# A change to a kernel

A Trainium2 kernel in Tile for eight cores. Each change is traced through the code before it is run; then its result is given, and at the end why.

## The inputs

From the reference program:

~~~python
kernel_name = 'mk_adaln_d1_jaxref_r8_7e01bd'
~~~

The reference program's inputs, by name, type and shape, before any split over the cores:

~~~text
L0_attn_x: bfloat16 [16, 256, 256]
L0_attn_w_qkv: bfloat16 [768, 256]
L0_attn_b_qkv: bfloat16 [768]
L0_attn_w_o: bfloat16 [256, 256]
L0_attn_b_o: bfloat16 [256]
L0_ffn_router_w: bfloat16 [8, 256]
L0_ffn_gate_w: bfloat16 [8, 512, 256]
L0_ffn_up_w: bfloat16 [8, 512, 256]
L0_ffn_down_w: bfloat16 [8, 256, 512]
L0_c: bfloat16 [16, 256]
L0_wmod: bfloat16 [256, 1536]
~~~

## The kernel

This version passes the check below. Parts that the changes do not touch are left out, as marked.

~~~python
from concourse import mybir
from concourse.kernels.custom_comms.operand import get_peer_info
from concourse.libnrt import PhysicalAddress
from concourse.replica_groups import logical_to_physical_core_id
from concourse.masks import make_identity, make_upper_triangular
BF = mybir.dt.bfloat16
F32 = mybir.dt.float32
I32 = mybir.dt.int32
EN = mybir.EngineType
ACT = mybir.ActivationFunctionType
ALU = mybir.AluOpType
X = mybir.AxisListType.X
P = 128
E = 8
def input_shard_spec():
    rows = ("core_a", "core_b", "hbm")
    return {"L0_attn_x": (rows, None, None), "L0_c": (rows, None)}
def kernel(tc, ins, outs):
    nc = tc.nc
    V, S, G, T, SY = nc.vector, nc.scalar, nc.gpsimd, nc.tensor, nc.sync
    x, c = ins["L0_attn_x"], ins["L0_c"]
    wqkv, bqkv = ins["L0_attn_w_qkv"], ins["L0_attn_b_qkv"]
# ... lines 23 to 31 left out
    ):
        def ps(tag, dt=F32):
            return pp.tile([P, 512 if dt == F32 else 1024], dt, name=f"ps{tag}" + ("" if dt == F32 else "h"), tag=tag, bufs={"A": 4, "B": 2, "C": 2}[tag])
        x_sb = cp.tile([P, 4, 256], BF, name="x_sb")
        xv = x[:, :, :].rearrange("b (n p) d -> p (b n) d", p=P)
        SY.dma_start(out=x_sb[:, 0:2, :], in_=xv[:, 0:2, :])
        cT = cp.tile([P, 2, 2], BF, name="cT")
        S.dma_start(out=cT[:].rearrange("p b k -> p (b k)"), in_=c[:, :].rearrange("b (k p) -> p (b k)", p=P), allow_slow_non_contiguous=True)
        wm = [cp.tile([P, 2, 512], BF, name=f"wm{i}") for i in range(3)]
        wmv = wmod[:, :].rearrange("(k p) m -> p k m", p=P)
        S.dma_start(out=wm[0][:], in_=wmv[:, :, 0:512])
        SY.dma_start(out=x_sb[:, 2:4, :], in_=xv[:, 2:4, :])
        S.preload_act_table(ACT.Silu)
        wT = cp.tile([P, 2, 768], BF, name="wT")
        SY.dma_start_transpose(out=wT[:], in_=wqkv[:, :])
        rows = cp.tile([8, P], BF, name="rows")
        G.dma_start(out=rows[0:6, :], in_=bqkv[:].rearrange("(n p) -> n p", p=P))
        G.dma_start(out=rows[6:8, :], in_=bo[:].rearrange("(n p) -> n p", p=P))
        rw_n = cp.tile([8, 256], BF, name="rw_n")
        SY.dma_start(out=rw_n[:], in_=rw[:, :])
        wo_n = cp.tile([P, 2, 256], BF, name="wo_n")
# ... lines 53 to 56 left out
        for e in range(E):
            for lst, nm, src, shp in ((gT, "g", gw, [P, 2, 512]), (uT, "u", uw, [P, 2, 512]), (dT, "d", dw, [P, 4, 256])):
                t = cp.tile(shp, BF, name=f"{nm}T{e}")
                SY.dma_start_transpose(out=t[:], in_=src[e])
                lst.append(t)
        dz = cp.tile([P, 512], BF, name="dz")
        V.memset(dz[:], 0.0)
        def warm(dst, n):
            for _ in range(n):
                T.matmul(dst, lhsT=dz[:, 0:P], rhs=dz[:, 0 : dst.free_size()], start=True, stop=True, skip_group_check=True)
        pz = ps("B")
        warm(pz[:], 7)
        mhalf = cp.tile([P, 4], F32, name="mhalf")
        V.memset(mhalf[:], -0.5)
        ident = cp.tile([P, P], BF, name="ident")
        make_identity(nc, ident[:])
        upper = cp.tile([P, P], BF, name="upper")
        make_upper_triangular(nc, upper[:])
        slot = cp.tile([P, 1], F32, name="slot")
        sl32 = cp.tile([P, 1], I32, name="sl32")
        G.iota(sl32[:], [[1, 1]], base=1, channel_multiplier=1)
        io32 = cp.tile([P, P], I32, name="io32")
        G.iota(io32[:], [[1, P]], base=1, channel_multiplier=0)
        vp = [cp.tile([P, 2, 16, 17], BF, name=f"vp{b}") for b in range(2)]
        for b in range(2):
            V.memset(vp[b][:, :, :, 16:17], 1.0)
        onesq = cp.tile([P, P], BF, name="onesq")
        iota1 = cp.tile([P, P], BF, name="iota1")
        tri = cp.tile([P, 8, 8], F32, name="tri")
        half = cp.tile([P, 2], F32, name="half")
        iv = ident[:].rearrange("p (j n r) -> p n j r", n=2, r=16)
        V.memset(tri[:], 0.0)
        mone = cp.tile([P, 1], F32, name="mone")
        V.memset(mone[:], -1.0)
        V.memset(onesq[:], 1.0)
        eps = cp.tile([P, 1], F32, name="eps")
        V.memset(eps[:], 1e-5)
        hm = cp.tile([P, 2, 4], F32, name="hm")
        def half_masks():
            for n in range(2):
                V.tensor_reduce(hm[:, n, :], iv[:, n], X, ALU.add)
            V.tensor_reduce(half[:], hm[:], X, ALU.add)
        for e in range(1, 8):
            V.memset(tri[:, e, 0:e], 1e-30)
        scf = cp.tile([P, 2, 2], F32, name="scf")
        sch = cp.tile([P, 2, 2], BF, name="sch")
        scl = cp.tile([P, 2, 2], BF, name="scl")
# ... lines 104 to 106 left out
        def mod_part(i, tag):
            pm = ps(tag)
            for m in range(4):
                for n, (k, sc) in enumerate(parts):
                    T.matmul(pm[:, 2 * m : 2 * m + 2], lhsT=wm[i][:, k, 128 * m : 128 * m + 128], rhs=sc[:, :, k], start=n == 0, stop=n == 3)
            return pm
        def mod_copy(i, pm):
            md = cp.tile([P, 2, 2, 2], F32, name=f"mod{i}")
            V.tensor_copy(md[:], pm[:, 0:8].rearrange("p (w k b) -> p w k b", w=2, k=2))
            return md[:, 0], md[:, 1]
        c1 = cp.tile([P, 2, 2], F32, name="c1")
        gab = cp.tile([P, 2, 2, 2], F32, name="gab")
        gaa = cp.tile([P, 2, 2, 2], F32, name="gaa")
        gas = cp.tile([P, 2, 2, 2], F32, name="gas")
        ga = gab[:, 0]
        bcol = cp.tile([P, 4, 2, 2], F32, name="bcol")
        brow = cp.tile([16, P], F32, name="brow")
        bdram = nc.dram_tensor("brow_dram", [16 * P], F32)
        ident32 = cp.tile([P, P], F32, name="ident32")
        bc = cp.tile([P, 4, 2, 256], F32, name="bc")
        def mod_rest(mod1, mod2):
            (ga_r, sb), (cb, gb_r) = mod1, mod2
            for i, src in enumerate((ga_r, gb_r)):
                V.scalar_tensor_tensor(gaa[:, i], src, -1.0, src, ALU.mult, ALU.max)
                V.tensor_scalar(gas[:, i], src, 0.0, 2.0, ALU.is_ge, ALU.mult)
            V.tensor_scalar(gaa[:], gaa[:], 0.25, None, ALU.max)
            V.scalar_tensor_tensor(gab[:], gas[:], -1.0, gaa[:], ALU.add, ALU.mult)
        def mod_cols(mod1, mod2):
            sb, cb = mod1[1], mod2[0]
            dst = [bcol[:, n].rearrange("p b k -> p k b") for n in range(4)]
            V.tensor_scalar(dst[0], cb, 1.0, None, ALU.add)
            V.tensor_copy(dst[1], sb)
            mod_rest(mod1, mod2)
            V.tensor_copy(dst[2], gab[:, 1])
            V.reciprocal(dst[3], gab[:, 1])
        def mod_rows():
            pr = ps("C")
            T.transpose(pr[0:16, 0:P], bcol[:].rearrange("p n b k -> p (n b k)"), ident32[:])
            V.tensor_copy(brow[:], pr[0:16, 0:P])
            scale_wo(0)
            G.dma_start(out=bdram[:].rearrange("(r p) -> r p", p=P), in_=brow[:])
            scale_wo(1)
            G.dma_start(out=bc[:].rearrange("p n b d -> p (n b d)"), in_=bdram[:].partition_broadcast(P))
        cols = cp.tile([P, 8], BF, name="cols")
        kb = cp.tile([P, 2], F32, name="kb")
        qb = cp.tile([P, 2], F32, name="qb")
        bog = cp.tile([P, 2, 2], BF, name="bog")
        rT = cp.tile([P, 2, 8], BF, name="rT")
        woT = [cp.tile([P, 2, 256], BF, name=f"woT{b}") for b in range(2)]
        def bias_columns():
            pt = ps("C", BF)
            T.transpose(pt[:, 0:8], rows[:], ident[0:8, 0:8])
            V.tensor_copy(cols[:], pt[:, 0:8])
            V.tensor_copy(qb[:], cols[:, 0:2])
            V.tensor_copy(kb[:], cols[:, 2:4])
        wogs = [cp.tile([P, 2, 256], BF, name=f"wog{b}") for b in range(2)]
        def scale_wo(b):
            for k in range(2):
                G.tensor_scalar(wogs[b][:, k, :], wo_n[:, k, :], ga[:, k, b : b + 1], None, ALU.mult)
        def out_weights_a(b):
            wog = wogs[b]
            pt = ps("C", BF)
            for t in range(2):
                for k in range(2):
                    T.transpose(pt[:, 256 * t + 128 * k : 256 * t + 128 * k + 128], wog[:, k, 128 * t : 128 * t + 128], ident[:])
            V.tensor_copy(woT[b][:], pt[:, 0:512].rearrange("p (t e) -> p t e", t=2))
        def out_weights_b():
            pb = ps("C")
# ... lines 175 to 178 left out
            bg = wp.tile([P, 2, 2], F32, name="bg")
            V.tensor_tensor(bg[:], ga, cols[:, 6:8].unsqueeze(2).to_broadcast([P, 2, 2]), ALU.mult)
            V.tensor_tensor(bog[:], bg[:], pb[:, 0:4].rearrange("p (m b) -> p m b", m=2), ALU.add)
            pr = ps("C", BF)
# ... lines 183 to 185 left out
        def rstd(mv, n, nm):
            rs = wp.tile([P, n], F32, name=f"rs{nm}")
            V.tensor_scalar(rs[:], mv[:, :, 1], 1e-5, None, ALU.add)
            G.tensor_tensor(rs[:], rs[:], mhalf[:, 0:n], ALU.pow)
            return rs
        hT = cp.tile([P, 2, 2, 256], BF, name="hT")
        mv1 = cp.tile([P, 4, 2], F32, name="mv1")
        hn1 = [cp.tile([P, 2, 256], BF, name=f"hn1{b}") for b in range(2)]
        rs1 = cp.tile([P, 4], F32, name="rs1")
        def norm1(b):
            st = wp.tile([P, 2, 6], F32, name="st1")
            two = slice(2 * b, 2 * b + 2)
            for i in range(2):
                V.bn_stats(st[:, i, :], x_sb[:, 2 * b + i, :])
            for i in range(2):
                V.bn_aggr(mv1[:, 2 * b + i, :], st[:, i, :])
            V.tensor_scalar(rs1[:, two], mv1[:, two, 1], 1e-5, None, ALU.add)
            G.tensor_tensor(rs1[:, two], rs1[:, two], mhalf[:, 0:2], ALU.pow)
        def center1(n):
            V.tensor_scalar(hn1[n // 2][:, n % 2, :], x_sb[:, n, :], mv1[:, n, 0:1], rs1[:, n : n + 1], ALU.subtract, ALU.mult)
        def modulate1(b):
            pts = [ps("C", BF) for k in range(2)]
            for k, pt in enumerate(pts):
                for i in range(2):
                    T.transpose(pt[:, 128 * i : 128 * i + 128], hn1[b][:, i, 128 * k : 128 * k + 128], ident[:])
            for k, pt in enumerate(pts):
                if b == 0 and k == 0:
                    S.activation(hT[:, k, b, :], pt[:, 0:256], ACT.Identity, bias=sa[:, k, b : b + 1], scale=c1[:, k, b : b + 1])
                else:
                    V.tensor_scalar(hT[:, k, b, :], pt[:, 0:256], c1[:, k, b : b + 1], sa[:, k, b : b + 1], ALU.mult, ALU.add)
        qT = cp.tile([P, 2, 2, 2, 256], BF, name="qT")
        kT = cp.tile([P, 2, 2, 256], BF, name="kT")
        def proj_qk(t, b, tags):
            pk = ps(tags[0])
            pq = ps(tags[1]) if len(tags) > 1 else pk
            o = 0 if len(tags) > 1 else 256
            for w, dst in ((1, pk[:, 0:256]), (0, pq[:, o : o + 256])):
                for k in range(2):
                    T.matmul(dst, lhsT=wT[:, k, 256 * w + 128 * t : 256 * w + 128 * t + 128], rhs=hT[:, k, b, :], start=k == 0, stop=k == 1)
            if len(tags) > 1:
                S.activation(kT[:, t, b, :], pk[:, 0:256], ACT.Identity, bias=kb[:, t : t + 1])
            else:
                V.tensor_scalar(kT[:, t, b, :], pk[:, 0:256], kb[:, t : t + 1], None, ALU.add)
            for n in range(2):
                V.tensor_scalar(qT[:, n, t, b, :], pq[:, o : o + 256], qb[:, t : t + 1], half[:, n : n + 1], ALU.add, ALU.mult)
        def proj_v(b):
            pv = ps("C")
            for i in range(2):
                for k in range(2):
                    T.matmul(pv[:, 256 * i : 256 * i + 256], lhsT=hT[:, k, b, 128 * i : 128 * i + 128], rhs=wT[:, k, 512:768], start=k == 0, stop=k == 1)
            V.tensor_copy(vp[b][:, :, :, 0:16], pv[:].rearrange("p (i h r) -> p i h r", i=2, r=16))
        class Group:
            pass
        order = [8 * t + 4 * jj + 2 * j + n for t in range(2) for jj in range(2) for n in range(2) for j in range(2)]
        def scores(G_):
            G_.p = {}
            for o in range(0, 16, 2):
                heads = order[o : o + 2]
                scs = [ps("A") for h in heads]
                for kt in range(2):
                    for h, sc in zip(heads, scs):
                        t, j, n = h // 8, h % 8 // 2, h % 2
                        r = slice(32 * j, 32 * j + 32)
                        T.matmul(sc[:, 256 * kt : 256 * kt + 256], lhsT=kT[r, t, G_.g, 128 * kt : 128 * kt + 128], rhs=qT[r, n, t, G_.g, :], start=True, stop=True)
                for h, sc in zip(heads, scs):
                    G_.p[h] = wp.tile([P, 2, 2, P], BF, name="pT", tag=f"pT{h}", bufs=1)
                    S.activation(G_.p[h][:], sc[:].rearrange("p (k i q) -> p k i q", i=2, k=2), ACT.Exp, scale=0.25)
                yield
        def weigh(G_):
            G_.po = [ps("B") for b in range(2)]
            yield
            for o in range(0, 16, 2):
                for h in order[o : o + 2]:
                    for i in range(2):
                        for kt in range(2):
                            T.matmul(G_.po[i][:, 17 * h : 17 * h + 17], lhsT=G_.p[h][:, kt, i, :], rhs=vp[G_.g][:, kt, h, :], start=kt == 0, stop=kt == 1, skip_group_check=True)
                yield
        def chain(G_, slow=False):
# ... lines 264 to 267 left out
            def inputs(tag, last):
                po = ps(tag)
                for i in range(2):
                    T.matmul(po[:, 256 * i : 256 * i + 256], lhsT=ident[:], rhs=x_sb[:, 2 * g + i, :], start=i == 0, stop=False, skip_group_check=True)
                for i in range(2):
                    for k in range(2):
                        o = 256 * i + 128 * k
                        T.matmul(po[:, o : o + 128], lhsT=bog[:, k, g : g + 1].to_broadcast([P, P]), rhs=ident[:], start=False, stop=last, skip_group_check=True)
                return po
            def flip(dst, src):
                pt = ps("C", BF)
                ptv = pt[:, 0:512].rearrange("p (k q) -> p k q", k=2)
                for i in range(2):
                    for k in range(2):
                        T.transpose(ptv[:, k, 128 * i : 128 * i + 128], src(i, k), ident[:])
                evac(dst[:], ptv)
            G_.x1 = cp.tile([P, 2, 256], F32, name=f"x1{sfx}")
            po = inputs("C", not ahead)
            if not ahead:
                S.copy(G_.x1[:], po[:].rearrange("p (i d) -> p i d", i=2))
            yield
            on = wp.tile([P, 2, 16, 16], BF, name="on")
            G_.rc = cp.tile([P, 2, 16], F32, name=f"rc{sfx}")
            povs = [po[:, 0:272].rearrange("p (h r) -> p h r", r=17) for po in G_.po]
            for b, pov in enumerate(povs):
                V.reciprocal(G_.rc[:, b, :], pov[:, :, 16])
            for b, pov in enumerate(povs):
                V.tensor_tensor(on[:, b], pov[:, :, 0:16], G_.rc[:, b, :].unsqueeze(2).to_broadcast([P, 16, 16]), ALU.mult)
            yield
            oT = wp.tile([P, 2, 256], BF, name="oT")
            flip(oT, lambda i, k: on[:, i, 8 * k : 8 * k + 8, :])
            yield
            if not ahead:
                po = ps("B")
            for i in range(2):
                for k in range(2):
                    T.matmul(po[:, 256 * i : 256 * i + 256], lhsT=oT[:, k, 128 * i : 128 * i + 128], rhs=woT[g][:, k, :], start=not ahead and i == 0 and k == 0, stop=k == 1, skip_group_check=True)
            x1 = po[:].rearrange("p (i d) -> p i d", i=2)
            yield
            st = wp.tile([P, 2, 6], F32, name="st")
            mv = wp.tile([P, 2, 2], F32, name="mv")
            if not ahead:
                V.tensor_tensor(G_.x1[:], G_.x1[:], x1, ALU.add)
                x1 = G_.x1[:]
            for i in range(2):
                V.bn_stats(st[:, i, :], x1[:, i, :])
            for i in range(2):
                V.bn_aggr(mv[:, i, :], st[:, i, :])
            rs = rstd(mv, 2, "f")
            G_.x1_copy = lambda: S.copy(G_.x1[:], x1)
            if slow:
                G_.x1_copy()
            hc = wp.tile([P, 2, 256], F32, name="hc")
            h2 = cp.tile([P, 2, 256], BF, name=f"h2{sfx}")
            def center():
                for i in range(2):
                    V.scalar_tensor_tensor(hc[:, i, :], x1[:, i, :], mv[:, i, 0:1], c1b[:, g, :], ALU.subtract, ALU.mult)
            if ahead:
                center()
            yield
            if not ahead:
                center()
            for i in range(2):
                V.scalar_tensor_tensor(h2[:, i, :], hc[:, i, :], rs[:, i : i + 1], sbb[:, g, :], ALU.mult, ALU.add)
            yield
            G_.h2T = h2T = wp.tile([P, 2, 256], BF, name="h2T")
            flip(h2T, lambda i, k: h2[:, i, 128 * k : 128 * k + 128])
            yield
            pl = ps("C")
            for i in range(2):
                for k in range(2):
                    T.matmul(pl[:, 8 * i : 8 * i + 8], lhsT=h2T[:, k, 128 * i : 128 * i + 128], rhs=rT[:, k, :], start=k == 0, stop=k == 1)
            lg = pl[:, 0:16].rearrange("p (i e) -> p i e", i=2)
            yield
            mx = wp.tile([P, 2], F32, name="mx")
            pe = wp.tile([P, 2, 8], F32, name="pe")
            z = wp.tile([P, 2], F32, name="z")
            z9 = wp.tile([P, 2], F32, name="z9")
            q = wp.tile([P, 2, 8, 8], F32, name="cmpq")
            sx = wp.tile([P, 2, 8], F32, name="sx")
            mask = cp.tile([P, 2, 8], BF, name=f"mask{sfx}")
            w = cp.tile([P, 2, 8], F32, name=f"w{sfx}")
            sl = wp.tile([P, 2, 8], F32, name="sl")
# ... lines 351 to 353 left out
            si = wp.tile([P, 2, 8], F32, name="si")
# ... lines 355 to 374 left out
            pc = ps("C")
# ... lines 376 to 378 left out
                warm(ps("A")[:, 0:256], 4)
            V.reciprocal(z[:], z[:])
            G_.pw = cp.tile([P, 2, 8, 2], F32, name=f"pw{g}")
# ... lines 382 to 384 left out
            sel = wp.tile([P, 2, E, P], BF, name="sel")
            G_.hg = cp.tile([P, 2, E, P], BF, name=f"hg{g}")
            yield
            def select(e2, eng=V, n=2):
                for i in range(2):
                    for e in range(e2, e2 + n):
                        eng.tensor_scalar(sel[:, i, e, :], iota1[:], G_.pos[:, i, e : e + 1], None, ALU.is_equal)
            def gather(e2, evac, n=2):
                pg = ps("C")
                m = 128 * n
                for k in range(2):
                    for i in range(2):
                        T.matmul(pg[:, m * k : m * k + m], lhsT=h2[:, i, 128 * k : 128 * k + 128], rhs=sel[:, i, e2 : e2 + n, :], start=i == 0, stop=i == 1)
                evac(G_.hg[:, :, e2 : e2 + n, :], pg[:, 0 : 2 * m].rearrange("p (k e s) -> p k e s", k=2, e=n))
# ... lines 399 to 419 left out
        def spread(G_):
            G_.selT = cp.tile([P, E, 2, P], BF, name=f"selT{G_.g}")
            pt = ps("C")
            T.transpose(pt[0:32, 0:P], G_.pw[:].rearrange("p n e i -> p (n e i)"), ident32[:])
            row = wp.tile([32, P], BF, name="pwrow")
            S.copy(row[:], pt[0:32, 0:P])
            dram = nc.dram_tensor(f"pw_dram{G_.g}", [2, 16 * P], BF)
            SY.dma_start(out=dram[:, :].rearrange("n (r p) -> (n r) p", p=P), in_=row[:])
            wide = cp.tile([P, 2, E, 2, P], BF, name=f"pww{G_.g}")
            wv = wide[:].rearrange("p n e i q -> p n (e i q)")
            for o in range(0, 16 * P, 8 * P):
                for n in range(2):
                    SY.dma_start(out=wv[:, n, o : o + 8 * P], in_=dram[n, o : o + 8 * P].partition_broadcast(P))
            yield
            for o in range(0, E, 2):
                V.scalar_tensor_tensor(G_.selT[:, o : o + 2], wide[:, 0, o : o + 2], slot[:], wide[:, 1, o : o + 2], ALU.is_equal, ALU.mult)
                yield
        def ffn(gs):
            todo = [(G_, e) for G_ in gs for e in range(E)]
            hs, ys = {}, {}
            def up(n):
                G_, e = todo[n]
                pgu = []
                for wt in (gT[e], uT[e]):
                    pg = ps("A")
                    for m in range(4):
                        for k in range(2):
                            T.matmul(pg[:, 128 * m : 128 * m + 128], lhsT=wt[:, k, 128 * m : 128 * m + 128], rhs=G_.hg[:, k, e, :], start=k == 0, stop=k == 1)
                    pgu.append(pg)
                return pgu
            def glu(n, pgu):
                sg = wp.tile([P, 512], BF, name="sg", bufs=3)
                hs[n] = wp.tile([P, 512], BF, name="hh", bufs=3)
                S.activation(sg[:], pgu[0][:], ACT.Silu)
                V.tensor_tensor(hs[n][:], sg[:], pgu[1][:], ALU.mult)
            def down(n):
                G_, e = todo[n]
                po = ps("A")
                for m in range(4):
                    T.matmul(po[:, 0:256], lhsT=hs[n][:, 128 * m : 128 * m + 128], rhs=dT[e][:, m, :], start=m == 0, stop=m == 3)
                ys[n] = wp.tile([P, 256], BF, name="y", bufs=8)
                S.copy(ys[n][:], po[:, 0:256])
            def scatter(n):
                G_, e = todo[n]
                if e == 0 and not G_.g:
                    G_.acc = ps("B")
                for i in range(2):
                    T.matmul(G_.acc[:, 256 * i : 256 * i + 256], lhsT=G_.selT[:, e, i, :], rhs=ys[n][:], start=e == 0 and i == 0 and not G_.g, stop=e == E - 1, skip_group_check=True)
                if e == E - 1:
                    G_.out = [cp.tile([P, 256], BF, name=f"mine{G_.g}{i}") for i in range(2)]
                    fo = wp.tile([P, 2, 256], F32, name="fo")
                    accv = G_.acc[:].rearrange("p (i d) -> p i d", i=2)
                    for i in range(2):
                        if G_.g:
                            V.tensor_tensor(G_.out[i][:], accv[:, i], gbb[:, G_.g], ALU.mult)
                        else:
                            V.tensor_tensor(fo[:, i], accv[:, i], gbb[:, G_.g], ALU.mult)
                            V.tensor_tensor(G_.out[i][:], fo[:, i], G_.x1[:, i], ALU.add)
            def scatters():
                for n in range(len(todo)):
                    scatter(n)
                    yield
            def experts():
                for n in range(len(todo) + 1):
                    if n < len(todo):
                        pgu = up(n)
                    yield
                    if n < len(todo):
                        glu(n, pgu)
                    yield
                    if n >= 1:
                        down(n - 1)
                    yield
            return experts(), scatters()
        flag = cp.tile([1, 16], F32, name="flag")
        flags = cp.tile([1, 8, 16], F32, name="flags")
        low = cp.tile([1, 1], F32, name="low")
        lowi = cp.tile([1, 1], I32, name="lowi")
        def guard(G_):
            ok = wp.tile([P, 2, 16], F32, name="ok")
            mn = wp.tile([P, 2], F32, name="mn")
            mb = wp.tile([P, 1], BF, name="mb")
            V.tensor_scalar(ok[:], G_.rc[:], 1e30, None, ALU.is_le)
            V.scalar_tensor_tensor(ok[:], G_.rc[:], 1e-30, ok[:], ALU.is_ge, ALU.mult)
            V.tensor_reduce(mn[:, 0:1], ok[:].rearrange("p i h -> p (i h)"), X, ALU.min)
            V.tensor_reduce(mn[:, 1:2], G_.pw[:, 0].rearrange("p e i -> p (e i)"), X, ALU.max)
            V.scalar_tensor_tensor(mb[:], mn[:, 1:2], 128.0, mn[:, 0:1], ALU.is_le, ALU.mult)
            yield
            pf = ps("C")
            T.matmul(pf[0:1, 0:1], lhsT=mb[:], rhs=onesq[:, 0:1], start=True, stop=True)
            V.tensor_copy(flag[:, 8 * G_.g : 8 * G_.g + 8], pf[0:1, 0:1].to_broadcast([1, 8]))
            yield
        def share():
            with tc.collective(replica_groups=[list(range(8))], shared_outs=[flags[:]], sems=1) as cc:
                (recv,) = cc.sems
                inc = cc.remote_dma_broadcast_einops(flags[:], flag[:], remote_sem=recv, repeat="R p f -> S p R f")
                cc.wait_inc(recv, inc, acquire=[flags[:]])
            yield
        def decide(gs):
            V.tensor_reduce(low[:], flags[:].rearrange("p r f -> p (r f)"), X, ALU.min)
            V.tensor_copy(lowi[:], low[:])
            v = nc.values_load(lowi[:], engines=[EN.PE, EN.Activation, EN.DVE, EN.Pool], min_val=0, max_val=128, skip_runtime_bounds_check_because="only compared with a constant")
            with tc.If(v < 128):
                for G_ in gs:
                    safe(G_)
                    send_again(G_)
        def safe(G_):
            F_ = Group()
            g = F_.g = G_.g
            F_.po = [ps("A") for b in range(2)]
            S.preload_act_table(ACT.Exp)
            for i in range(2):
                for h in range(16):
                    t, j, n = h // 8, h % 8 // 2, h % 2
                    r = slice(32 * j, 32 * j + 32)
                    sc = ps("A")
                    T.matmul(sc[:, 0:256], lhsT=qT[r, n, t, g, 128 * i : 128 * i + 128], rhs=kT[r, t, g, :], start=True, stop=True)
                    mx = wp.tile([P, 1], F32, name="smx")
                    V.tensor_reduce(mx[:], sc[:, 0:256], X, ALU.max)
                    V.tensor_scalar(mx[:], mx[:], -0.25, None, ALU.mult)
                    p_ = wp.tile([P, 256], BF, name="sp")
                    S.activation(p_[:], sc[:, 0:256], ACT.Exp, scale=0.25, bias=mx[:])
                    pt = ps("C", BF)
                    for kt in range(2):
                        T.transpose(pt[:, 128 * kt : 128 * kt + 128], p_[:, 128 * kt : 128 * kt + 128], ident[:])
                    pT = wp.tile([P, 256], BF, name="spT")
                    V.tensor_copy(pT[:], pt[:, 0:256])
                    for kt in range(2):
                        T.matmul(F_.po[i][:, 17 * h : 17 * h + 17], lhsT=pT[:, 128 * kt : 128 * kt + 128], rhs=vp[g][:, kt, h, :], start=kt == 0, stop=kt == 1, skip_group_check=True)
            ch = chain(F_, slow=True)
            for _ in range(10):
                next(ch)
            V.reciprocal(F_.z[:], F_.z[:])
            V.tensor_tensor(F_.w[:], F_.pe[:], F_.z[:].unsqueeze(2).to_broadcast([P, 2, 8]), ALU.mult)
            V.tensor_tensor(F_.w[:], F_.w[:], F_.mask[:], ALU.mult)
            acc = wp.tile([P, 2, 256], F32, name="fo")
            for e in range(E):
                hh = wp.tile([P, 4, 256], BF, name="shh", tag="hc")
                for m in range(4):
                    pg = ps("A")
                    for n, wt in enumerate((gT[e], uT[e])):
                        for k in range(2):
                            T.matmul(pg[:, 256 * n : 256 * n + 256], lhsT=wt[:, k, 128 * m : 128 * m + 128], rhs=F_.h2T[:, k, :], start=k == 0, stop=k == 1)
                    sg = wp.tile([P, 256], BF, name="ssg")
                    S.activation(sg[:], pg[:, 0:256], ACT.Silu)
                    V.tensor_tensor(hh[:, m, :], sg[:], pg[:, 256:512], ALU.mult)
                for i in range(2):
                    py = ps("A")
# ... lines 568 to 571 left out
                    else:
                        V.scalar_tensor_tensor(acc[:, i], py[:, 0:256], F_.w[:, i, e : e + 1], acc[:, i], ALU.mult, ALU.add)
            for i in range(2):
                V.tensor_tensor(acc[:, i], acc[:, i], gbb[:, g], ALU.mult)
                V.tensor_tensor(G_.out[i][:], acc[:, i], F_.x1[:, i], ALU.add)
        ov = out[:, :, :].rearrange("(r b) (i p) d -> b p r i d", r=8, p=P)
        def to_rank(arm, r, dst):
            base = arm.logical - arm.logical % 8
            src, to = (PhysicalAddress.from_phys(logical_to_physical_core_id(base + n), node_id=arm.node_id_4) for n in (r, dst))
            return get_peer_info(src, to)
        def send(G_):
            g = G_.g
            with tc.collective(replica_groups=[list(range(8))], shared_outs=[e[:] for e in G_.every], sems=2, alternate_barrier_sems=True) as cc:
                for arm in tc.SwitchCoreId(engines=[EN.Pool], n=128):
                    rank = arm.logical % 8
                    for i, every in enumerate(G_.every):
                        to = to_rank(arm, rank, 0)
                        cc.remote_dma(every[:, rank, :], G_.out[i][:], remote_sem=cc.sems[i], pid=to.peer_pid, routing_id=to.peer_routing_id, dma_engine_mask=to.peer_dma_mask)
                    if rank == 0:
                        inc = sum(to_rank(arm, r, 0).peer_dma_mask.bit_count() for r in range(8))
                        for i, every in enumerate(G_.every):
                            cc.wait_inc(cc.sems[i], inc, acquire=[every[:]])
            for i, every in enumerate(G_.every):
                eng = (SY, SY) if g == 0 else (SY, S)
                for h in range(2):
                    eng[h].dma_start(out=ov[g, :, 4 * h : 4 * h + 4, i], in_=every[:, 4 * h : 4 * h + 4, :])
            yield
        def send_again(G_):
            for i, every in enumerate(G_.every):
                with tc.collective(replica_groups=[list(range(8))], shared_outs=[every[:]], sems=1) as cc:
                    (recv,) = cc.sems
                    inc = cc.remote_dma_broadcast_einops(every[:], G_.out[i][:], remote_sem=recv, repeat="R p f -> S p R f")
                    cc.wait_inc(recv, inc, acquire=[every[:]])
                G.dma_start(out=ov[G_.g, :, :, i], in_=every[:])
        def consts():
            V.tensor_copy(iota1[:], io32[:])
            V.tensor_copy(slot[:], sl32[:])
        def weave(plan, **gens):
            done = dict.fromkeys(gens, -1)
            for word in plan.split():
                name, _, n = word.partition(".")
                for _ in range(int(n) - done[name] if n else 1):
                    next(gens[name])
                    done[name] += 1
        groups = [Group(), Group()]
        for g, G_ in enumerate(groups):
            G_.g = g
        norm1(0)
        V.tensor_copy(sch[:], scf[:])
        V.tensor_tensor(scl[:], scf[:], sch[:], ALU.subtract)
        half_masks()
        V.tensor_copy(ident32[:], ident[:])
        warm(pz[:, 0:256], 4)
        pm0 = mod_part(0, "A")
        for n in range(2):
# ... lines 627 to 634 left out
        def setup():
            proj_qk(1, 0, "B")
            yield
            norm1(1)
            for n in range(2, 4):
                center1(n)
            yield
            pm1, pm2 = mod_part(1, "C"), mod_part(2, "C")
            mod1, mod2 = mod_copy(1, pm1), mod_copy(2, pm2)
            mod_cols(mod1, mod2)
            yield
            mod_rows()
            yield
            proj_v(0)
            yield
            modulate1(1)
            yield
            proj_qk(0, 1, "C")
            yield
            proj_qk(1, 1, "C")
            yield
            proj_v(1)
            yield
            out_weights_a(0)
            yield
            out_weights_a(1)
            yield
            out_weights_b()
            consts()
            for G_ in groups:
                G_.every = [cp.tile([P, 8, 256], BF, name=f"every{G_.g}{i}") for i in range(2)]
                for every in G_.every:
                    G.memset(every[:], 0.0)
            yield
        def residual(G_):
            xg = wp.tile([P, 2, 256], F32, name="xg", tag="fo")
            parts_ = [wp.tile([P, 2, 256], BF, name=f"xg{n}", tag=f"pT{n}", bufs=1) for n in range(2)]
            G.tensor_tensor(xg[:], G_.x1[:], igb[:, G_.g].unsqueeze(1).to_broadcast([P, 2, 256]), ALU.mult)
            yield
            S.copy(parts_[0][:], xg[:])
            G.tensor_tensor(parts_[1][:], xg[:], parts_[0][:], ALU.subtract)
            yield
            G_.acc = ps("B")
            for n, xp in enumerate(parts_):
                T.matmul(G_.acc[:], lhsT=ident[:], rhs=xp[:].rearrange("p i d -> p (i d)"), start=n == 0, stop=False, skip_group_check=True)
            yield
        def load_silu():
            S.preload_act_table(ACT.Silu)
            yield
        def copy_x1(G_):
            G_.x1_copy()
            yield
        def keep_warm(dst):
            while True:
                warm(dst() if callable(dst) else dst, 1)
                yield
        experts, scatters = ffn(groups)
        c1b, sbb, gbb, igb = (bc[:, n] for n in range(4))
        weave(
            "A0.0 S.0 u u A0.1 S.1 u u A0.2 S.2 u A0.3 S.3 u S.4 A0.4 S.5 W0.0 w w S.6 A0.5 W0.2 w S.7 S.8 A0.6 W0.4 w S.9 S.10 A0.7 "
            "S.11 W0.5 w A1.0 K0.0 W0.7 W0.8 K0.1 W1.0 A1.1 A1.2 v v v K0.2 v A1.3 K0.3 v v W1.1 K1.0 A1.4 v W1.2 v v v K0.5 A1.5 "
            "W1.3 v v K0.6 C0 A1.6 v v W1.4 K0.7 v W1.5 K0.8 A1.7 L0 v v v v W1.6 v v v W1.7 W1.8 K0.11 B0.0 K0.13 F.0 K1.1 F.1 K0.14 "
            "K1.2 F.3 F.4 K1.3 F.5 K1.4 F.7 Q.0 K1.5 F.8 F.10 B0.2 K0.15 Q.1 F.11 K1.6 F.13 K1.8 K0.16 F.14 K1.9 F.16 F.17 F.18 K1.10 "
            "R.1 Q.2 F.19 F.20 K1.11 B0.4 F.22 B1.0 K1.12 F.23 R.3 K1.13 F.25 X.0 Y.0 K1.14 F.26 R.5 F.28 B1.2 F.29 R.6 F.31 X.1 Y.1 "
            "Z B1.4 F.32 R.7 O0 "
            "K1.15 F.34 F.35 R.8 K1.16 F.37 F.38 R.9 F.40 F.41 R.11 F.43 F.44 R.12 F.46 F.47 R.13 F.49 F.50 R.15 O1 ",
            A0=scores(groups[0]), A1=scores(groups[1]), W0=weigh(groups[0]), W1=weigh(groups[1]),
            K0=chain(groups[0]), K1=chain(groups[1]), F=experts, R=scatters, S=setup(), L0=load_silu(), C0=copy_x1(groups[0]), X=guard(groups[0]), Y=guard(groups[1]), Z=share(), O0=send(groups[0]), O1=send(groups[1]), B0=spread(groups[0]), B1=spread(groups[1]), Q=residual(groups[1]), u=keep_warm(pz[:, 0:240]), w=keep_warm(lambda: groups[0].po[1][:, 272:512]), v=keep_warm(lambda: groups[1].po[0][:, 272:512]),
        )
        decide(groups)
~~~

## The check

Each version is built for the chip and then run in the instruction-level simulator with its race detector on. The run must end, and the outputs must be finite and agree with the reference within bounds. A version can fail by a data race, a semaphore race, a deadlock, NaN or inf, wrong values, a read of memory that it has not written, or a refusal by the build. The simulator fills memory that was never written with NaN and refuses most reads of bytes that still belong to an earlier tile. Tile gives a tile its slot at its first write; tiles of one tag take their slots in the order in which the code first writes them, while other ready work may be reordered; a deadlock over slots is found when the kernel is built. The race detector takes semaphore waits and drains, with what follows from them, as order. Queue order serves between TensorE's matmuls and transposes, except in the row-tile case below; on another engine it does not order a compute instruction's write after an earlier compute instruction's read, whatever the distance. It also counts as data races, when nothing orders them, two engines on one PSUM bank and 32-partition quadrant, reads included; two matmuls from different row tiles of one tiling mode into one bank and quadrant; and two Pool instructions in which different Q7 cores both read or both write the same 16 partitions, the cores being counted from each operand's start partition. A wait on an engine's compute instruction covers its earlier compute instructions. Most reads of SBUF or PSUM bytes last written under another tensor's name are refused, padding included.

## Change 1, to the kernel above

~~~diff
--- before.py
+++ after.py
@@ -239,26 +239,29 @@
         order = [8 * t + 4 * jj + 2 * j + n for t in range(2) for jj in range(2) for n in range(2) for j in range(2)]
         def scores(G_):
             G_.p = {}
-            for o in range(0, 16, 2):
-                heads = order[o : o + 2]
-                scs = [ps("A") for h in heads]
+            for a in range(8):
+                b, heads = a // 4, order[4 * (a % 4) : 4 * (a % 4) + 4]
+                scs = [ps("A") for j in range(2)]
                 for kt in range(2):
-                    for h, sc in zip(heads, scs):
+                    for m, h in enumerate(heads):
                         t, j, n = h // 8, h % 8 // 2, h % 2
                         r = slice(32 * j, 32 * j + 32)
-                        T.matmul(sc[:, 256 * kt : 256 * kt + 256], lhsT=kT[r, t, G_.g, 128 * kt : 128 * kt + 128], rhs=qT[r, n, t, G_.g, :], start=True, stop=True)
-                for h, sc in zip(heads, scs):
-                    G_.p[h] = wp.tile([P, 2, 2, P], BF, name="pT", tag=f"pT{h}", bufs=1)
-                    S.activation(G_.p[h][:], sc[:].rearrange("p (k i q) -> p k i q", i=2, k=2), ACT.Exp, scale=0.25)
+                        o = 256 * (m // 2) + 128 * kt
+                        T.matmul(scs[m % 2][:, o : o + 128], lhsT=kT[r, t, b, 128 * kt : 128 * kt + 128], rhs=qT[r, n, t, b, 128 * G_.g : 128 * G_.g + 128], start=True, stop=True)
+                for j, sc in enumerate(scs):
+                    p_ = wp.tile([P, 2, 2, P], BF, name="pT", tag=f"pT{2 * a + j}", bufs=1)
+                    S.activation(p_[:], sc[:].rearrange("p (m k q) -> p m k q", m=2, k=2), ACT.Exp, scale=0.25)
+                    for m in range(2):
+                        G_.p[b, heads[2 * m + j]] = p_[:, m]
                 yield
         def weigh(G_):
             G_.po = [ps("B") for b in range(2)]
             yield
-            for o in range(0, 16, 2):
-                for h in order[o : o + 2]:
-                    for i in range(2):
-                        for kt in range(2):
-                            T.matmul(G_.po[i][:, 17 * h : 17 * h + 17], lhsT=G_.p[h][:, kt, i, :], rhs=vp[G_.g][:, kt, h, :], start=kt == 0, stop=kt == 1, skip_group_check=True)
+            for a in range(8):
+                b = a // 4
+                for h in order[4 * (a % 4) : 4 * (a % 4) + 4]:
+                    for kt in range(2):
+                        T.matmul(G_.po[b][:, 17 * h : 17 * h + 17], lhsT=G_.p[b, h][:, kt, :], rhs=vp[b][:, kt, h, :], start=kt == 0, stop=kt == 1, skip_group_check=True)
                 yield
         def chain(G_, slow=False):
             g = G_.g
@@ -268,19 +271,12 @@
             def inputs(tag, last):
                 po = ps(tag)
                 for i in range(2):
-                    T.matmul(po[:, 256 * i : 256 * i + 256], lhsT=ident[:], rhs=x_sb[:, 2 * g + i, :], start=i == 0, stop=False, skip_group_check=True)
+                    T.matmul(po[:, 256 * i : 256 * i + 256], lhsT=ident[:], rhs=x_sb[:, 2 * i + g, :], start=i == 0, stop=False, skip_group_check=True)
                 for i in range(2):
                     for k in range(2):
                         o = 256 * i + 128 * k
-                        T.matmul(po[:, o : o + 128], lhsT=bog[:, k, g : g + 1].to_broadcast([P, P]), rhs=ident[:], start=False, stop=last, skip_group_check=True)
+                        T.matmul(po[:, o : o + 128], lhsT=bog[:, k, i : i + 1].to_broadcast([P, P]), rhs=ident[:], start=False, stop=last, skip_group_check=True)
                 return po
-            def flip(dst, src):
-                pt = ps("C", BF)
-                ptv = pt[:, 0:512].rearrange("p (k q) -> p k q", k=2)
-                for i in range(2):
-                    for k in range(2):
-                        T.transpose(ptv[:, k, 128 * i : 128 * i + 128], src(i, k), ident[:])
-                evac(dst[:], ptv)
             G_.x1 = cp.tile([P, 2, 256], F32, name=f"x1{sfx}")
             po = inputs("C", not ahead)
             if not ahead:
@@ -288,55 +284,68 @@
             yield
             on = wp.tile([P, 2, 16, 16], BF, name="on")
             G_.rc = cp.tile([P, 2, 16], F32, name=f"rc{sfx}")
-            povs = [po[:, 0:272].rearrange("p (h r) -> p h r", r=17) for po in G_.po]
-            for b, pov in enumerate(povs):
-                V.reciprocal(G_.rc[:, b, :], pov[:, :, 16])
-            for b, pov in enumerate(povs):
-                V.tensor_tensor(on[:, b], pov[:, :, 0:16], G_.rc[:, b, :].unsqueeze(2).to_broadcast([P, 16, 16]), ALU.mult)
-            yield
-            oT = wp.tile([P, 2, 256], BF, name="oT")
-            flip(oT, lambda i, k: on[:, i, 8 * k : 8 * k + 8, :])
+            oT = wp.tile([P, 2, 2, P], BF, name="oT")
+            G_.h2T = h2T = wp.tile([P, 2, 2, P], BF, name="h2T")
+            hc = wp.tile([P, 2, 256], F32, name="hc")
+            h2 = cp.tile([P, 2, 256], BF, name=f"h2{sfx}")
+            st = wp.tile([P, 2, 6], F32, name="st")
+            mv = wp.tile([P, 2, 2], F32, name="mv")
+            rs = [None, None]
+            x1 = po[:].rearrange("p (i d) -> p i d", i=2) if ahead else G_.x1[:]
+            def heads(i):
+                pov = G_.po[i][:, 0:272].rearrange("p (h r) -> p h r", r=17)
+                V.reciprocal(G_.rc[:, i, :], pov[:, :, 16])
+                V.tensor_tensor(on[:, i], pov[:, :, 0:16], G_.rc[:, i, :].unsqueeze(2).to_broadcast([P, 16, 16]), ALU.mult)
+            def flip(dst, src):
+                pt = ps("C", BF)
+                for k in range(2):
+                    T.transpose(pt[:, 128 * k : 128 * k + 128], src(k), ident[:])
+                evac(dst, pt[:, 0:256].rearrange("p (k q) -> p k q", k=2))
+            def project(i):
+                for k in range(2):
+                    T.matmul(po[:, 256 * i : 256 * i + 256], lhsT=oT[:, i, k, :], rhs=woT[i][:, k, :], start=not ahead and i == 0 and k == 0, stop=k == 1, skip_group_check=True)
+            def stats(i):
+                if not ahead:
+                    V.tensor_tensor(G_.x1[:, i], G_.x1[:, i], po[:, 256 * i : 256 * i + 256], ALU.add)
+                V.bn_stats(st[:, i, :], x1[:, i, :])
+                V.bn_aggr(mv[:, i, :], st[:, i, :])
+                rs[i] = rstd(mv[:, i : i + 1, :], 1, f"f{i}")
+            def modulate(i):
+                V.scalar_tensor_tensor(hc[:, i, :], x1[:, i, :], mv[:, i, 0:1], c1b[:, i, :], ALU.subtract, ALU.mult)
+                V.scalar_tensor_tensor(h2[:, i, :], hc[:, i, :], rs[i][:], sbb[:, i, :], ALU.mult, ALU.add)
+            heads(0)
+            yield
+            flip(oT[:, 0], lambda k: on[:, 0, 8 * k : 8 * k + 8, :])
             yield
             if not ahead:
                 po = ps("B")
-            for i in range(2):
-                for k in range(2):
-                    T.matmul(po[:, 256 * i : 256 * i + 256], lhsT=oT[:, k, 128 * i : 128 * i + 128], rhs=woT[g][:, k, :], start=not ahead and i == 0 and k == 0, stop=k == 1, skip_group_check=True)
-            x1 = po[:].rearrange("p (i d) -> p i d", i=2)
-            yield
-            st = wp.tile([P, 2, 6], F32, name="st")
-            mv = wp.tile([P, 2, 2], F32, name="mv")
-            if not ahead:
-                V.tensor_tensor(G_.x1[:], G_.x1[:], x1, ALU.add)
-                x1 = G_.x1[:]
-            for i in range(2):
-                V.bn_stats(st[:, i, :], x1[:, i, :])
-            for i in range(2):
-                V.bn_aggr(mv[:, i, :], st[:, i, :])
-            rs = rstd(mv, 2, "f")
+            project(0)
+            yield
+            stats(0)
+            yield
+            heads(1)
+            yield
+            flip(oT[:, 1], lambda k: on[:, 1, 8 * k : 8 * k + 8, :])
+            yield
+            project(1)
+            yield
+            modulate(0)
+            yield
+            stats(1)
             G_.x1_copy = lambda: S.copy(G_.x1[:], x1)
             if slow:
                 G_.x1_copy()
-            hc = wp.tile([P, 2, 256], F32, name="hc")
-            h2 = cp.tile([P, 2, 256], BF, name=f"h2{sfx}")
-            def center():
-                for i in range(2):
-                    V.scalar_tensor_tensor(hc[:, i, :], x1[:, i, :], mv[:, i, 0:1], c1b[:, g, :], ALU.subtract, ALU.mult)
-            if ahead:
-                center()
-            yield
-            if not ahead:
-                center()
-            for i in range(2):
-                V.scalar_tensor_tensor(h2[:, i, :], hc[:, i, :], rs[:, i : i + 1], sbb[:, g, :], ALU.mult, ALU.add)
-            yield
-            G_.h2T = h2T = wp.tile([P, 2, 256], BF, name="h2T")
-            flip(h2T, lambda i, k: h2[:, i, 128 * k : 128 * k + 128])
+            yield
+            flip(h2T[:, 0], lambda k: h2[:, 0, 128 * k : 128 * k + 128])
+            yield
+            modulate(1)
+            yield
+            flip(h2T[:, 1], lambda k: h2[:, 1, 128 * k : 128 * k + 128])
             yield
             pl = ps("C")
             for i in range(2):
                 for k in range(2):
-                    T.matmul(pl[:, 8 * i : 8 * i + 8], lhsT=h2T[:, k, 128 * i : 128 * i + 128], rhs=rT[:, k, :], start=k == 0, stop=k == 1)
+                    T.matmul(pl[:, 8 * i : 8 * i + 8], lhsT=h2T[:, i, k, :], rhs=rT[:, k, :], start=k == 0, stop=k == 1)
             lg = pl[:, 0:16].rearrange("p (i e) -> p i e", i=2)
             yield
             mx = wp.tile([P, 2], F32, name="mx")
@@ -471,9 +480,9 @@
                     accv = G_.acc[:].rearrange("p (i d) -> p i d", i=2)
                     for i in range(2):
                         if G_.g:
-                            V.tensor_tensor(G_.out[i][:], accv[:, i], gbb[:, G_.g], ALU.mult)
+                            V.tensor_tensor(G_.out[i][:], accv[:, i], gbb[:, i], ALU.mult)
                         else:
-                            V.tensor_tensor(fo[:, i], accv[:, i], gbb[:, G_.g], ALU.mult)
+                            V.tensor_tensor(fo[:, i], accv[:, i], gbb[:, i], ALU.mult)
                             V.tensor_tensor(G_.out[i][:], fo[:, i], G_.x1[:, i], ALU.add)
             def scatters():
                 for n in range(len(todo)):
@@ -528,12 +537,12 @@
             g = F_.g = G_.g
             F_.po = [ps("A") for b in range(2)]
             S.preload_act_table(ACT.Exp)
-            for i in range(2):
+            for b in range(2):
                 for h in range(16):
                     t, j, n = h // 8, h % 8 // 2, h % 2
                     r = slice(32 * j, 32 * j + 32)
                     sc = ps("A")
-                    T.matmul(sc[:, 0:256], lhsT=qT[r, n, t, g, 128 * i : 128 * i + 128], rhs=kT[r, t, g, :], start=True, stop=True)
+                    T.matmul(sc[:, 0:256], lhsT=qT[r, n, t, b, 128 * g : 128 * g + 128], rhs=kT[r, t, b, :], start=True, stop=True)
                     mx = wp.tile([P, 1], F32, name="smx")
                     V.tensor_reduce(mx[:], sc[:, 0:256], X, ALU.max)
                     V.tensor_scalar(mx[:], mx[:], -0.25, None, ALU.mult)
@@ -545,9 +554,9 @@
                     pT = wp.tile([P, 256], BF, name="spT")
                     V.tensor_copy(pT[:], pt[:, 0:256])
                     for kt in range(2):
-                        T.matmul(F_.po[i][:, 17 * h : 17 * h + 17], lhsT=pT[:, 128 * kt : 128 * kt + 128], rhs=vp[g][:, kt, h, :], start=kt == 0, stop=kt == 1, skip_group_check=True)
+                        T.matmul(F_.po[b][:, 17 * h : 17 * h + 17], lhsT=pT[:, 128 * kt : 128 * kt + 128], rhs=vp[b][:, kt, h, :], start=kt == 0, stop=kt == 1, skip_group_check=True)
             ch = chain(F_, slow=True)
-            for _ in range(10):
+            for _ in range(16):
                 next(ch)
             V.reciprocal(F_.z[:], F_.z[:])
             V.tensor_tensor(F_.w[:], F_.pe[:], F_.z[:].unsqueeze(2).to_broadcast([P, 2, 8]), ALU.mult)
@@ -559,7 +568,7 @@
                     pg = ps("A")
                     for n, wt in enumerate((gT[e], uT[e])):
                         for k in range(2):
-                            T.matmul(pg[:, 256 * n : 256 * n + 256], lhsT=wt[:, k, 128 * m : 128 * m + 128], rhs=F_.h2T[:, k, :], start=k == 0, stop=k == 1)
+                            T.matmul(pg[:, 256 * n : 256 * n + 256], lhsT=wt[:, k, 128 * m : 128 * m + 128], rhs=F_.h2T[:, :, k, :], start=k == 0, stop=k == 1)
                     sg = wp.tile([P, 256], BF, name="ssg")
                     S.activation(sg[:], pg[:, 0:256], ACT.Silu)
                     V.tensor_tensor(hh[:, m, :], sg[:], pg[:, 256:512], ALU.mult)
@@ -572,9 +581,9 @@
                     else:
                         V.scalar_tensor_tensor(acc[:, i], py[:, 0:256], F_.w[:, i, e : e + 1], acc[:, i], ALU.mult, ALU.add)
             for i in range(2):
-                V.tensor_tensor(acc[:, i], acc[:, i], gbb[:, g], ALU.mult)
+                V.tensor_tensor(acc[:, i], acc[:, i], gbb[:, i], ALU.mult)
                 V.tensor_tensor(G_.out[i][:], acc[:, i], F_.x1[:, i], ALU.add)
-        ov = out[:, :, :].rearrange("(r b) (i p) d -> b p r i d", r=8, p=P)
+        ov = out[:, :, :].rearrange("(r b) (g p) d -> g p r b d", r=8, p=P)
         def to_rank(arm, r, dst):
             base = arm.logical - arm.logical % 8
             src, to = (PhysicalAddress.from_phys(logical_to_physical_core_id(base + n), node_id=arm.node_id_4) for n in (r, dst))
@@ -620,6 +629,7 @@
         V.tensor_copy(sch[:], scf[:])
         V.tensor_tensor(scl[:], scf[:], sch[:], ALU.subtract)
         half_masks()
+        norm1(1)
         V.tensor_copy(ident32[:], ident[:])
         warm(pz[:, 0:256], 4)
         pm0 = mod_part(0, "A")
@@ -635,9 +645,9 @@
         def setup():
             proj_qk(1, 0, "B")
             yield
-            norm1(1)
             for n in range(2, 4):
                 center1(n)
+            modulate1(1)
             yield
             pm1, pm2 = mod_part(1, "C"), mod_part(2, "C")
             mod1, mod2 = mod_copy(1, pm1), mod_copy(2, pm2)
@@ -645,13 +655,11 @@
             yield
             mod_rows()
             yield
+            proj_qk(0, 1, "C")
+            yield
+            proj_qk(1, 1, "C")
+            yield
             proj_v(0)
-            yield
-            modulate1(1)
-            yield
-            proj_qk(0, 1, "C")
-            yield
-            proj_qk(1, 1, "C")
             yield
             proj_v(1)
             yield
@@ -669,7 +677,7 @@
         def residual(G_):
             xg = wp.tile([P, 2, 256], F32, name="xg", tag="fo")
             parts_ = [wp.tile([P, 2, 256], BF, name=f"xg{n}", tag=f"pT{n}", bufs=1) for n in range(2)]
-            G.tensor_tensor(xg[:], G_.x1[:], igb[:, G_.g].unsqueeze(1).to_broadcast([P, 2, 256]), ALU.mult)
+            G.tensor_tensor(xg[:], G_.x1[:], igb, ALU.mult)
             yield
             S.copy(parts_[0][:], xg[:])
             G.tensor_tensor(parts_[1][:], xg[:], parts_[0][:], ALU.subtract)
@@ -691,12 +699,12 @@
         experts, scatters = ffn(groups)
         c1b, sbb, gbb, igb = (bc[:, n] for n in range(4))
         weave(
-            "A0.0 S.0 u u A0.1 S.1 u u A0.2 S.2 u A0.3 S.3 u S.4 A0.4 S.5 W0.0 w w S.6 A0.5 W0.2 w S.7 S.8 A0.6 W0.4 w S.9 S.10 A0.7 "
-            "S.11 W0.5 w A1.0 K0.0 W0.7 W0.8 K0.1 W1.0 A1.1 A1.2 v v v K0.2 v A1.3 K0.3 v v W1.1 K1.0 A1.4 v W1.2 v v v K0.5 A1.5 "
-            "W1.3 v v K0.6 C0 A1.6 v v W1.4 K0.7 v W1.5 K0.8 A1.7 L0 v v v v W1.6 v v v W1.7 W1.8 K0.11 B0.0 K0.13 F.0 K1.1 F.1 K0.14 "
-            "K1.2 F.3 F.4 K1.3 F.5 K1.4 F.7 Q.0 K1.5 F.8 F.10 B0.2 K0.15 Q.1 F.11 K1.6 F.13 K1.8 K0.16 F.14 K1.9 F.16 F.17 F.18 K1.10 "
-            "R.1 Q.2 F.19 F.20 K1.11 B0.4 F.22 B1.0 K1.12 F.23 R.3 K1.13 F.25 X.0 Y.0 K1.14 F.26 R.5 F.28 B1.2 F.29 R.6 F.31 X.1 Y.1 "
-            "Z B1.4 F.32 R.7 O0 "
+            "A0.0 S.0 u u A0.1 S.1 u u A0.2 S.2 u A0.3 S.3 u S.4 A0.4 u S.5 S.6 A0.5 W0.0 w S.7 W0.2 A0.6 w W0.3 S.8 W0.4 S.9 A0.7 "
+            "S.10 W0.5 K0.0 K0.1 w K0.2 A1.0 W0.6 K0.3 K0.4 W0.7 w W0.8 K0.5 W1.0 A1.1 v K0.6 v v K0.7 K0.8 A1.2 v v W1.1 K0.9 K0.10 "
+            "A1.3 v v W1.2 K0.11 K1.0 A1.4 v v K0.12 W1.3 v v K0.13 C0 A1.5 W1.4 K1.1 v K0.14 K1.2 A1.6 v W1.5 K0.15 K1.3 v A1.7 L0 "
+            "W1.6 K1.4 v v W1.7 W1.8 K0.17 B0.0 K0.19 F.0 K1.5 F.1 K0.20 K1.6 F.3 F.4 K1.7 F.5 K1.9 F.7 Q.0 K1.11 F.8 F.10 B0.2 K0.21 "
+            "Q.1 F.11 K1.12 F.13 K1.14 K0.22 F.14 K1.15 F.16 F.17 F.18 K1.16 R.1 Q.2 F.19 F.20 K1.17 B0.4 F.22 B1.0 K1.18 F.23 R.3 "
+            "K1.19 F.25 X.0 Y.0 K1.20 F.26 R.5 F.28 B1.2 F.29 R.6 F.31 X.1 Y.1 Z B1.4 F.32 R.7 O0 "
             "K1.15 F.34 F.35 R.8 K1.16 F.37 F.38 R.9 F.40 F.41 R.11 F.43 F.44 R.12 F.46 F.47 R.13 F.49 F.50 R.15 O1 ",
             A0=scores(groups[0]), A1=scores(groups[1]), W0=weigh(groups[0]), W1=weigh(groups[1]),
             K0=chain(groups[0]), K1=chain(groups[1]), F=experts, R=scatters, S=setup(), L0=load_silu(), C0=copy_x1(groups[0]), X=guard(groups[0]), Y=guard(groups[1]), Z=share(), O0=send(groups[0]), O1=send(groups[1]), B0=spread(groups[0]), B1=spread(groups[1]), Q=residual(groups[1]), u=keep_warm(pz[:, 0:240]), w=keep_warm(lambda: groups[0].po[1][:, 272:512]), v=keep_warm(lambda: groups[1].po[0][:, 272:512]),
~~~

### Trace

1. The diff, in order.
   - `scores`: groups now cover 128 query rows of both batches; A banks hold two heads; tags `pT0`..`pT15` are re-keyed.
   - `weigh`: `po[b]` is indexed by batch.
   - `chain`: `inputs` takes `x_sb[:, 2 * i + g, :]`; work is split per `i` into `heads`, `flip`, `project`, `stats`, `modulate`, giving more yields; `oT` and `h2T` become `[P,2,2,P]`.
   - `scatter`, `safe`, `residual`: gate and weights go by `i`; `safe` steps 16 instead of 10.
   - `ov`: now `"(r b) (g p) d -> g p r b d"`.
   - `norm1(1)` moves before the modulation; `modulate1(1)` and the batch-1 projections move earlier in `setup`, which loses a yield.
   - `weave`: the plan string is rewritten except its last line.

2. Do two row tiles meet in one bank in `scores`? `order` starts 0,2,1,3,4,6,5,7. For a=0, m=0..3 are heads 0,2,1,3 with j = 0,1,0,1. `scs[m % 2]` puts heads 0,1 (row tile 0) in one bank and heads 2,3 (row tile 1) in the other. For a=1, heads 4,6,5,7 have j = 2,3,2,3; a=7 is heads 12,14,13,15, again paired by row tile. Each bank has one row tile, so there is no collision.

3. Does the layout match its readers? Offset `256 * (m // 2) + 128 * kt` matches `(m k q)`. `p_[:, m]` goes to `heads[2 * m + j]`: for j=1, m=1 that is heads[3], written with m=3 at 256. `weigh` uses `[:, kt, :]` and `vp[b]`. The two orders agree.

4. Are tiles written before `A0` and `W0` read them? `setup` yields: S.0 proj_qk(1,0), S.1 centers and modulate1(1), S.2 mod, S.3 rows, S.4 qk(0,1), S.5 qk(1,1), S.6 v(0), S.7 v(1), S.8, S.9 weights, S.10 the rest. A0.4 (b=1, t=0) follows S.4; A0.6 (t=1) follows S.5. W0.1, run by `W0.2`, follows S.6; W0.5 follows S.10. K0.0 follows S.10 and therefore `bog`. A1.0 rewrites `pT0`, `pT1`, last read at W0.1. All are traced in a proper order.

5. The warming matmuls: does `w` with `start=True` in `groups[0].po[1]` spoil sums? It clears written-bits in the bank, not data, as the Trainium skill's PSUM page states. Each kt pair completes inside one weigh step, with no `w` between its members. The values stand.

6. Could slots of tag B deadlock? `groups[1].po` takes both B slots once `heads(0)` and `heads(1)` of K0 have read the old pair (K0.1, K0.5, both before W1.0). K1.3 first-writes `po = ps("B")` if group 1 is not `ahead` (the definition is left out). Three `v` steps after K1.3 still write `groups[1].po[0]`. Those matmuls read only `dz`, and depend on earlier accesses of `po[0]`, not on K1's projection. They are other ready work that can be ordered ahead, freeing the slot. No cycle is visible.

7. Tag C: if group 0 is `ahead`, its `po` keeps one of two C slots from K0.0 to C0, after K0.13. The readers `modulate(0)` (K0.8), `stats(1)` (K0.9) and `modulate(1)` (K0.11) precede C0. Other C tiles in that span are one at a time: flips, K1.0's input sum, `pl` at K0.13. One slot suffices for the printed part.

8. Chain step numbers. Old yields: 0 inputs, 1 `on`, 2 flip, 3 project, 4 stats, 5 `h2`, 6 flip, 7 `pl`. New: 0 inputs, 1 heads(0), 2 flip, 3 project(0), 4 stats(0), 5 heads(1), 6 flip, 7 project(1), 8 modulate(0), 9 stats(1), 10 flip, 11 modulate(1), 12 flip, 13 `pl`. Every later step shifts by 6, which agrees with `range(16)` in `safe` and with K0.16 becoming K0.22.

9. Does K1 receive the same shift everywhere? Old K1.10 to K1.14 become K1.16 to K1.20. The last plan line is unchanged context: `"K1.15 F.34 F.35 R.8 K1.16 F.37 ..."`. In `weave`, `range(int(n) - done[name] if n else 1)` with done["K1"] = 20 gives `range(-5)` for `K1.15`. Then `K1.16` gives `range(-4)`. Both are empty, so nothing is raised and neither step runs. The old steps 15 and 16, now 21 and 22, are never traced for group 1.

10. What do those steps hold? Lines 399 to 419 are left out, so their text is not seen. The printed pieces bound it: `hg` is written in `gather(e2, evac, n=2)`, two experts a call. In the passing plan, F.3n is `up(n)`. For group 0, K0.13 precedes `up(0)`, K0.14 precedes `up(2)` at F.6, K0.15 precedes `up(4)` at F.12, and K0.16 precedes `up(6)` at F.18. For group 1, K1.13 precedes `up(8)` at F.24, K1.14 precedes `up(10)` at F.30, K1.15 precedes `up(12)` at F.36, and K1.16 precedes `up(14)` at F.42. The schedule fits gathers at steps 14 to 16, two experts each. The skipped pair is then experts 4,5 and 6,7 of group 1.

11. Does anything else write those bytes? `G_.hg = cp.tile([P, 2, E, P], BF, name=f"hg{g}")` has its own name per group, and the printed writer is `gather` alone. `up(12)` has `todo[12]` = (group 1, e=4) and issues `T.matmul(..., rhs=G_.hg[:, k, e, :], ...)`. F.37 still advances F through step 36. The matmul therefore reads columns of `hg1` for e=4 that were never written, on every schedule.

12. Remaining places. `ov` with g as row half and b per batch fits `out[i]` by batch. `igb` is `[P,2,256]`, equal in shape to `G_.x1`, and all operands of that Pool op are in SBUF. `h2T[:, :, k, :]` gives 256 moving columns. `norm1(1)` reads `x_sb[:, 2:4]`, loaded by the second DMA. These agree.

13. Weighing: the slot question of step 6 is possible but closes on the printed dependencies. The stale `K1.15` and `K1.16` are certain, with only the content of two hidden steps inferred from the schedule. The forecast is a read of never-written `hg1` bytes by the expert matmul of group 1, e=4; NaN in the output would be its consequence, met later.

Verdict before the run: it reads memory that it has not written, or goes out of bounds (chance of passing: 4 in 100).

### Result

The version deadlocked.

~~~text
concourse.bass_interp.DeadlockException: Deadlock detected!
Tile psB_918 (needed by I-919, InstMatmult from kernel.py::306) is waiting for a slot of tag 'B' of pool 'ps' (bufs=2); all of that tag's slots are held by psB_706, psB_707.
If the tiles on a line above must be live at the same time, raise bufs= for their tag or give some of them another tag.
Core 0, ins I-920, InstMatmult from kernel.py::306 deadlocked waiting for instruction I-919, InstMatmult from kernel.py::306 to start in instruction I-920
Core 0, ins I-921, InstMatmult from kernel.py::66 deadlocked waiting for instruction I-920, InstMatmult from kernel.py::306 to start in instruction I-921
Core 0, ins I-924, InstMatmult from kernel.py::250 deadlocked waiting for instruction I-921, InstMatmult from kernel.py::66 to start in instruction I-924
Core 0, ins I-925, InstMatmult from kernel.py::250 deadlocked waiting for instruction I-924, InstMatmult from kernel.py::250 to start in instruction I-925
Core 0, ins I-926, InstMatmult from kernel.py::250 deadlocked waiting for instruction I-925, InstMatmult from kernel.py::250 to start in instruction I-926
Core 0, ins I-928, InstMatmult from kernel.py::250 deadlocked waiting for instruction I-927, InstMatmult from kernels/tile_own_3d6
~~~

## Trying a fix

Project's first matmul, I-919 (`kernel.py::306`), needs `psB_918`, while `psB_706` and `psB_707` hold both B slots. The scores matmul I-924 fits `A1.7`, so this is `K1.3`, and the holders are `groups[1].po`. Step 6 let the warming run ahead, but I-921 (`::66`) waits behind I-920 (`::306`). `po[0]` is read at `K1.1`, yet three `v` steps after `K1.3` still write it; `po[1]` needs `W1.6` to `W1.8` and `K1.5`. The new order `K1.3 v A1.7` set this off. The message is cut at I-928. A repair can end `po[0]` before `K1.3`. Warming `po[1]`, live through every `v`, does so without moving steps. Separately, stale `K1.15` and `K1.16` (step 9) become `K1.21` and `K1.22`.

~~~diff
--- before.py
+++ after.py
@@ -706,7 +706,7 @@
             "Q.1 F.11 K1.12 F.13 K1.14 K0.22 F.14 K1.15 F.16 F.17 F.18 K1.16 R.1 Q.2 F.19 F.20 K1.17 B0.4 F.22 B1.0 K1.18 F.23 R.3 "
             "K1.19 F.25 X.0 Y.0 K1.20 F.26 R.5 F.28 B1.2 F.29 R.6 F.31 X.1 Y.1 Z B1.4 F.32 R.7 O0 "
-            "K1.15 F.34 F.35 R.8 K1.16 F.37 F.38 R.9 F.40 F.41 R.11 F.43 F.44 R.12 F.46 F.47 R.13 F.49 F.50 R.15 O1 ",
+            "K1.21 F.34 F.35 R.8 K1.22 F.37 F.38 R.9 F.40 F.41 R.11 F.43 F.44 R.12 F.46 F.47 R.13 F.49 F.50 R.15 O1 ",
             A0=scores(groups[0]), A1=scores(groups[1]), W0=weigh(groups[0]), W1=weigh(groups[1]),
-            K0=chain(groups[0]), K1=chain(groups[1]), F=experts, R=scatters, S=setup(), L0=load_silu(), C0=copy_x1(groups[0]), X=guard(groups[0]), Y=guard(groups[1]), Z=share(), O0=send(groups[0]), O1=send(groups[1]), B0=spread(groups[0]), B1=spread(groups[1]), Q=residual(groups[1]), u=keep_warm(pz[:, 0:240]), w=keep_warm(lambda: groups[0].po[1][:, 272:512]), v=keep_warm(lambda: groups[1].po[0][:, 272:512]),
+            K0=chain(groups[0]), K1=chain(groups[1]), F=experts, R=scatters, S=setup(), L0=load_silu(), C0=copy_x1(groups[0]), X=guard(groups[0]), Y=guard(groups[1]), Z=share(), O0=send(groups[0]), O1=send(groups[1]), B0=spread(groups[0]), B1=spread(groups[1]), Q=residual(groups[1]), u=keep_warm(pz[:, 0:240]), w=keep_warm(lambda: groups[0].po[1][:, 272:512]), v=keep_warm(lambda: groups[1].po[1][:, 272:512]),
         )
         decide(groups)
~~~

With the patch `po[0]` ends at `K1.1`, so `K1.3` gets its slot while `po[1]` keeps the other until `K1.5`. The last `v` precedes `W1.8`, and no `v` falls inside a kt pair, so columns 0 to 271 keep their sums. `Q.2` and the first scatter find both slots free again. The renumbered chain steps write the last experts' `hg1`. The main risk is a further fault in left-out lines or pool counts that the deadlock hid. Chance of passing: 82 in 100.

The patched version passed the check.

The run confirms that build and check pass with both hunks; neither was tested alone, and the patched version was not run on a chip. The patch cures the slot cycle and gives up no printed step. Removing the three `v` steps after `K1.3` is another place to mend it. The forecast's "write the last experts' `hg1`" rests on left-out lines: step 10 only inferred that these steps gather experts 4 to 7.

## Why change 1 failed

A slot frees only after every traced access to its tile, warming matmuls included; that is Tile's release. The order in which TensorE holds a later warming matmul behind the blocked one comes from the message. Before the change, K1.1 came after W1.8 and every `v` preceded K1.3. Both weighing tiles were therefore past their last matmul and past the reads of K1.1 when the third tile was requested.

On a chip. The build stops while the instructions are being ordered, so no program exists and nothing reaches a chip.

The trace in hindsight. Step 6 stood on the right spot and closed it wrongly. It named K1.3, `ps("B")` and the three later `v` steps, then said they "can be ordered ahead, freeing the slot". That assumed the warming matmul was free to be moved past blocked TensorE work, while the message has I-921 waiting for I-920 to start.

Step 6 also did not list the later accessors of the second holder, `po[1]`, at W1.6 to W1.8 and K1.5. The printed plan shows both tiles with accesses traced after the request for a third.

Step 13 repeated the false close, that the slot question "closes on the printed dependencies", and put the read of `hg1` first, although a build that stops over slots runs nothing. The stale numbers of steps 9 to 11 are plain in the plan, but their effect was not run. The patched version prints `K1.21` and `K1.22` in their place.

To carry over. When a plan moves the first write of a tile ahead of other work, list for each slot of its tag the last access in traced order, on any engine, warming matmuls included. One slot must come free without the new tile. A holder stays held if a later access to it waits for the new tile, or is kept in an engine's order behind the blocked first write. Do not rely on reordering to move such an access ahead.
